# A change to a kernel

A Trainium2 kernel in raw Bass. Each change is traced through the code before it is run; then its result is given, and at the end why.

## The inputs

From the reference program:

~~~python
kernel_name = 'mk_flamingo_gated_d1_seqx_r8_8587a5'
~~~

The reference program's inputs, by name, type and shape:

~~~text
x: float32 [16, 256, 128]
ctx_1024: float32 [16, 1601, 128]
g_xattn: float32 [1]
g_ffn: float32 [1]
L0_xattn_Wk: float32 [128, 128]
L0_xattn_Wv: float32 [128, 128]
L0_xattn_bv: float32 [128]
L0_xattn_Wq: float32 [128, 128]
L0_xattn_bq: float32 [128]
L0_xattn_Wo: float32 [128, 128]
L0_xattn_bo: float32 [128]
L0_ffn_router_w: float32 [8, 128]
L0_ffn_expert_gate: float32 [8, 128, 256]
L0_ffn_expert_up: float32 [8, 128, 256]
L0_ffn_expert_down: float32 [8, 256, 128]
L0_ffn_shared_gate: float32 [128, 256]
L0_ffn_shared_up: float32 [128, 256]
L0_ffn_shared_down: float32 [256, 128]
~~~

## The kernel

This version passes the check below. Parts that the changes do not touch are left out, as marked.

~~~python
import concourse.bass as bass
from concourse import mybir
from contextlib import ExitStack
F32 = mybir.dt.float32
F32R = mybir.dt.float32r
I32 = mybir.dt.int32
U32 = mybir.dt.uint32
ALU = mybir.AluOpType
ACT = mybir.ActivationFunctionType
AX = mybir.AxisListType
def flamingo_layer(nc, x, ctx_t, ctx_n, ctx_tail, gates, wq, wk, wv, wo_t, bq, bv, bo,
                   router_t, expert_gu, expert_down, shared_gu, shared_down, out):
    B, D, NK = ctx_t.shape
    T = x.shape[1] // 128
    NT = B * T
    E = router_t.shape[1]
    FF = expert_down.shape[1]
    FC = FF // 128
    BANK = 512
    KC = -(-NK // 128)
    KF = NK // 128
    KR = NK - KF * 128
    SB = -(-NK // BANK)
    NKP = NK + NK % 2
    HALF = 2 * BANK
    SCALE = float(D) ** -0.5
    EPS = 1e-5
    REGION = NT + 1
    NJ = NT + E - 1
    SPARE = NJ - NT
    ROWS = (E * REGION + SPARE) * 128
    SLOTS = -(-NJ // 4) * 4
    EARLY = 8
    DEPTH = 4
    assert D == 128 and T == 2 and SB == 4 and KC - KF == 1 and B % 2 == 0 and FC == 2 and EARLY % 2 == 0
    sorted_x = nc.dram_tensor("sorted_x", (ROWS, D), F32).ap()
    sorted_y = nc.dram_tensor("sorted_y", (NJ * 128, D), F32).ap()
    ctx = ExitStack()
    with ctx:
        def sb(name, shape, dt=F32):
            return ctx.enter_context(nc.sbuf_tensor(name, shape, dt))
        def pb(name, shape, dt=F32):
            return ctx.enter_context(nc.psum_tensor(name, shape, dt))
        X = sb("X", [128, B, T, D])
# ... lines 45 to 67 left out
        ones = sb("ones", [128, 128])
        zeros = sb("zeros", [128, 128])
        before = sb("before", [128, 128])
        powers = sb("powers", [128, 2, T])
# ... lines 72 to 89 left out
        top = sb("top", [128, 2, T])
# ... lines 91 to 93 left out
        seen = sb("seen", [128, T, E])
        place = sb("place", [128, T, E])
# ... lines 96 to 99 left out
        shift = sb("shift", [128, E])
        row_shift = sb("row_shift", [128, NT])
        row_of = sb("row_of", [128, NT], U32)
        e_top = sb("e_top", [128, T])
        score = sb("score", [128, T])
        xs = [sb(f"xs{i}", [128, T, D]) for i in range(2)]
        count_f = sb("count_f", [128, E])
# ... lines 107 to 133 left out
        ps_count = ps_q[:, 256 + 2 * T * E:256 + 2 * T * E + E]
# ... lines 135 to 148 left out
        S = {n: ctx.enter_context(nc.semaphore(n)) for n in names}
        def ring(name, n):
            return [ctx.enter_context(nc.semaphore(f"{name}{i}")) for i in range(n)]
        ctx_t_in = ring("ctx_t_in", 2)
        ctx_n_in = ring("ctx_n_in", 2)
        scattered = ring("scattered", 2)
# ... lines 155 to 157 left out
        block = ctx.enter_context(nc.Block())
        def wait(eng, name, count):
            if type(count) is int and count <= 0:
                return
            eng.wait_ge(S[name] if type(name) is str else name, count)
        def settle(eng):
            eng.sem_inc(S["settled"], 1)
        def over_batches(eng, step):
            def alone(b):
                step(b, b // 2, b % 2, lambda k: 0 <= b + k < B)
            for b in range(5):
                alone(b)
            with eng.Fori(2, B // 2 - 1) as i:
                step(2 * i + 1, i, 1, lambda k: True)
                step(2 * i + 2, i + 1, 0, lambda k: True)
            for b in range(B - 1, B + 3):
                alone(b)
        SEGMENTS = [(0, EARLY, 0, False), (EARLY, NJ, 0, True), (EARLY + NJ, NT - EARLY, EARLY, False)]
        def over_items(eng, count, step):
            def alone(m):
                step(m, m // DEPTH, m % DEPTH, lambda k: 0 <= m + k < count)
            looped = max(0, (count - 1) // DEPTH - 2)
            for m in range(2 * DEPTH):
                alone(m)
            if looped:
                with eng.Fori(2, 2 + looped) as i:
                    for k in range(DEPTH):
                        step(DEPTH * i + k, i, k, lambda n: True)
            for m in range(DEPTH * (2 + looped), count + 2):
                alone(m)
# ... lines 188 to 265 left out
        def _(pool):
# ... lines 267 to 292 left out
            def low_part(b, par):
                wait(pool, "ctx_hi_ready", b + 1)
                pool.tensor_tensor(ctx_lo[par][:, 0:NK], ctx_raw[par][:, 0:NK], ctx_hi[par][:, 0:NK].bitcast(F32),
                                   ALU.subtract).then_inc(S["ctx_lo_ready"], 1)
            def add_bias(b):
                wait(pool, "xn_ready", b + 1)
                settle(pool)
                pool.tensor_tensor(X[:, b, :, :], X[:, b, :, :],
                                   b_vo[:, :].rearrange("p (o d) -> p o d", o=1).to_broadcast([128, T, D]),
                                   ALU.add).then_inc(S["x_bias_ready"], 1)
            def scatter(b, half, par):
                wait(pool, "e_top_ready", b + 1)
                settle(pool)
                pool.tensor_scalar(e_top[:, :], e_top[:, :], 1.0, None, ALU.add).then_inc(S["score_part"], 1)
                wait(pool, "score_part", b + 1)
                pool.tensor_tensor(score[:, :], e_top[:, :], powers[:, 1, :], ALU.pow).then_inc(S["score_ready"], 1)
                wait(pool, "score_ready", b + 1)
                wait(pool, scattered[par], 16 * T * half)
                pool.tensor_tensor(xs[par][:, :, :], xn2[par][:, :, :],
                                   score[:, :].rearrange("p (t o) -> p t o", o=1).to_broadcast([128, T, D]),
# ... lines 313 to 319 left out
            def step(b, half, par, has):
                if has(-2):
                    reciprocal_std2(b - 2, par)
                if has(1):
                    reciprocal_std(b + 1, 1 - par)
                    low_part(b + 1, 1 - par)
                    add_bias(b + 1)
                if has(-3):
                    scatter(b - 3, half + (par - 3) // 2, 1 - par)
            reciprocal_std(0, 0)
            low_part(0, 0)
            pool.wait_ge(S["fold_ready"], 4)
            add_bias(0)
            over_batches(pool, step)
            pool.wait_ge(S["rows_final"], 1)
            for k in range(DEPTH):
                pool.wait_ge(y_sorted_out[k], 16 * len(range(k, NJ, DEPTH)))
# ... lines 337 to 341 left out
        def _(act):
# ... lines 343 to 348 left out
            def keep_xn_t(b):
                wait(act, "xt_done", b + 1)
                wait(act, "query_done", b)
                act.activation(xn_t[:, :], ps_q[:, 0:T * 128], ACT.Copy).then_inc(S["xt_ready"], 1)
            def query_high(b, par):
                wait(act, "query_done", b + 1)
                wait(act, "scores_done", 2 * SB * (b - 1))
                act.activation(q_hi[par][:, :], ps_q[:, T * 128:], ACT.Identity, bias=c_qk[:, 0:1]).then_inc(S["q_hi_ready"], 1)
# ... lines 357 to 363 left out
            def keep_turned(b, par, t, g):
                if t == 0:
                    wait(act, "pv_done", b - 1)
                wait(act, "turned_done", 4 * (T * b + t) + g + 1)
                act.activation(probs_t[par][:, 4 * g:4 * g + 4, t, :],
                               ps_t[0][:, :].rearrange("p (c q) -> p c q", c=4), ACT.Copy).then_inc(S["pt_act"], 1)
# ... lines 370 to 373 left out
            def keep_xn2_t(b):
                wait(act, "xn2_turned", b + 1)
                wait(act, "logits_done", b)
                act.activation(xn2_new[:, :], ps_q[:, 0:T * 128], ACT.Copy).then_inc(S["xn2_new_ready"], 1)
                act.activation(xn2_t[:, bass.ds(T * b, T), :], ps_q[:, 0:T * 128].rearrange("p (t q) -> p t q", t=T),
                               ACT.Copy).then_inc(S["xn2_t_ready"], 1)
            def exp_top(b, par):
                wait(act, "top_ready", b + 1)
                wait(act, "score_ready", b)
                act.activation(e_top[:, :], top[:, par, :], ACT.Exp, scale=-1.0).then_inc(S["e_top_ready"], 1)
            def step(b, half, par, has):
                if has(-1):
                    keep_turned(b - 1, 1 - par, 1, 0)
                    keep_turned(b - 1, 1 - par, 1, 2)
                if has(0):
                    exponentials(b, par, 0)
                if has(-3):
                    exp_top(b - 3, 1 - par)
                if has(1):
                    high_part(b + 1, half + (par + 1) // 2, 1 - par)
                if has(-2):
                    keep_xn2_t(b - 2)
                if has(0):
                    keep_turned(b, par, 0, 0)
                    keep_turned(b, par, 0, 2)
                if has(1):
                    keep_xn_t(b + 1)
                if has(0):
                    exponentials(b, par, 1)
                if has(1):
                    query_high(b + 1, 1 - par)
                if has(-1):
                    keep_o(b - 1)
            act.wait_ge(S["pad_ready"], 5)
            high_part(0, 0, 0)
            keep_xn_t(0)
            act.wait_ge(S["fold_ready"], 2)
            query_high(0, 0)
            over_batches(act, step)
            for base, count, _, _ in SEGMENTS:
                def item(m, group, k, has):
                    j = k % 2
                    if has(0):
                        wait(act, "gu_done", base + m + 1)
                        act.activation(silu[j][:, :], ps_gu[j][:, 0:FF], ACT.Silu).then_inc(S["silu_ready"], 1)
                    if has(-1):
                        wait(act, "hid_turned", base + m)
                        act.activation(hid_t[1 - j][:, :, :], ps_ht[1 - j][:, 0:FF].rearrange("p (c q) -> p c q", c=FC),
                                       ACT.Copy).then_inc(S["hid_t_ready"], 1)
                over_items(act, count, item)
        @block.vector
        def _(dve):
            for i in range(2):
                dve.memset(ctx_hi[i][:, NK:NKP].bitcast(F32), 0.0).then_inc(S["pad_ready"], 1)
                dve.memset(ctx_lo[i][:, NK:NKP].bitcast(F32), 0.0).then_inc(S["pad_ready"], 1)
            dve.memset(seen[:, :, :], 0.0).then_inc(S["pad_ready"], 1)
            def statistics(b, par):
                wait(dve, "stats_ready", b)
                settle(dve)
                for t in range(T):
                    last = dve.bn_stats(stats[:, t, :], X[:, b, t, :])
                last.then_inc(S["stats_part"], 1)
                wait(dve, "stats_part", b + 1)
                wait(dve, "xn_ready", b - 1)
                settle(dve)
                for t in range(T):
                    last = dve.bn_aggr(mv[:, par, t, :], stats[:, t, :])
                last.then_inc(S["stats_ready"], 1)
            def normalize(b, par):
                wait(dve, "rstd_ready", b + 1)
                wait(dve, "xt_done", b)
                for t in range(T):
                    last = dve.tensor_scalar(xn[:, t, :], X[:, b, t, :], mv[:, par, t, 0:1], rstd[:, par, t:t + 1],
                                             ALU.subtract, ALU.mult)
                last.then_inc(S["xn_ready"], 1)
            def part_max(b, t, k):
                tile = T * b + t
                lo, hi = ((0, HALF), (HALF, NK))[k]
                wait(dve, "scores_done", SB * tile + 2 * k + 2)
                dve.tensor_reduce(mx[:, t, k:k + 1], ps_s[:, lo:hi], AX.X, ALU.max, negate=True).then_inc(S["max_part"], 1)
                if k == 1:
                    wait(dve, "max_part", 2 * tile + 2)
                    dve.tensor_tensor(neg_max[:, t:t + 1], mx[:, t, 0:1], mx[:, t, 1:2], ALU.min).then_inc(S["neg_max_ready"], 1)
            def keep_turned(b, par, t, g):
                if t == 0:
                    wait(dve, "pv_done", b - 1)
                wait(dve, "turned_done", 4 * (T * b + t) + g + 1)
                if g == 1:
                    dve.tensor_copy(probs_t[par][:, 4:8, t, :], ps_t[1][:, :].rearrange("p (c q) -> p c q", c=4)).then_inc(S["pt_dve"], 1)
                else:
                    dve.tensor_copy(probs_t[par][0:KR, KF, t, :], ps_t[1][0:KR, 0:128]).then_inc(S["pt_dve"], 1)
            def query_low(b, par):
                wait(dve, "q_hi_ready", b + 1)
                dve.scalar_tensor_tensor(out=q_lo[par][:, :], in0=ps_q[:, T * 128:], scalar=c_qk[:, 0:1],
                                         in1=q_hi[par][:, :].bitcast(F32), op0=ALU.add, op1=ALU.subtract).then_inc(S["q_lo_ready"], 1)
            def result(b, par):
                wait(dve, "exp_done", 2 * T * b + 2 * T)
                wait(dve, "x2_ready", b)
                dve.tensor_tensor(den_sum[:, :], den[:, par, :, 0], den[:, par, :, 1], ALU.add).then_inc(S["den_part"], 1)
                wait(dve, "den_part", b + 1)
                dve.reciprocal(den_inv[:, :], den_sum[:, :]).then_inc(S["den_ready"], 1)
                wait(dve, "den_ready", b + 1)
                wait(dve, "proj_done", b + 1)
                wait(dve, "x_bias_ready", b + 1)
                for t in range(T):
                    last = dve.scalar_tensor_tensor(out=X[:, b, t, :], in0=ps_o[:, (T + t) * 128:(T + t + 1) * 128],
                                                    scalar=den_inv[:, t:t + 1], in1=X[:, b, t, :], op0=ALU.mult, op1=ALU.add)
                last.then_inc(S["x2_ready"], 1)
            def statistics2(b, par):
                wait(dve, "x2_ready", b + 1)
                wait(dve, "stats2_ready", b)
                settle(dve)
                for t in range(T):
                    last = dve.bn_stats(stats2[:, t, :], X[:, b, t, :])
                last.then_inc(S["stats2_part"], 1)
                wait(dve, "stats2_part", b + 1)
                wait(dve, "xn2_ready", b - 1)
                settle(dve)
                for t in range(T):
                    last = dve.bn_aggr(mv2[:, par, t, :], stats2[:, t, :])
                last.then_inc(S["stats2_ready"], 1)
            def normalize2(b, par):
                wait(dve, "rstd2_ready", b + 1)
                wait(dve, "xn2_turned", b - 1)
                wait(dve, "xs_ready", b - 1)
                for t in range(T):
                    last = dve.tensor_scalar(xn2[par][:, t, :], X[:, b, t, :], mv2[:, par, t, 0:1], rstd2[:, par, t:t + 1],
                                             ALU.subtract, ALU.mult)
                last.then_inc(S["xn2_ready"], 1)
            def bcast(v):
                return v.rearrange("p (t o) -> p t o", o=1).to_broadcast([128, T, E])
            def find_top(b, par):
                wait(dve, "logits_done", b + 1)
                wait(dve, "e_top_ready", b - 1)
                dve.tensor_reduce(top[:, par, :], ps_logit, AX.X, ALU.max).then_inc(S["top_ready"], 1)
                wait(dve, "top_ready", b + 1)
                wait(dve, "route_step", 3 * b)
                dve.tensor_tensor(tie[:, :, :], ps_logit, bcast(top[:, par, :]), ALU.is_equal).then_inc(S["route_step"], 1)
            def choose(b, par):
                wait(dve, "route_step", 3 * b + 1)
                dve.tensor_tensor(tie[:, :, :], tie[:, :, :], rank_f[:, :, :], ALU.mult).then_inc(S["route_step"], 1)
                wait(dve, "route_step", 3 * b + 2)
                dve.tensor_reduce(first[:, :], tie[:, :, :], AX.X, ALU.max).then_inc(S["route_step"], 1)
                wait(dve, "route_step", 3 * b + 3)
                dve.tensor_tensor(onehot[:, par, :, :], tie[:, :, :], bcast(first[:, :]), ALU.is_equal).then_inc(S["onehot_ready"], 1)
                wait(dve, "onehot_ready", b + 1)
                wait(dve, "seen_step", b)
                dve.tensor_tensor(seen[:, 1, :], seen[:, 0, :], onehot[:, par, 0, :], ALU.add).then_inc(S["seen_ready"], 1)
            def find_place(b, par):
                wait(dve, "places_done", b + 1)
                wait(dve, "xn2_t_ready", b + 2 if type(b) is not int else min(b + 2, B))
                dve.tensor_tensor(place[:, :, :], ps_place, region_f[:, :, :], ALU.add).then_inc(S["place_step"], 1)
                wait(dve, "place_step", 3 * b + 1)
                dve.tensor_tensor(place[:, :, :], place[:, :, :], onehot[:, par, :, :], ALU.mult).then_inc(S["place_step"], 1)
                wait(dve, "place_step", 3 * b + 2)
                dve.tensor_reduce(row_f[:, :], place[:, :, :], AX.X, ALU.add).then_inc(S["place_step"], 1)
                wait(dve, "place_step", 3 * b + 3)
                wait(dve, scattered[par], 16 * T * b_half(b))
                dve.tensor_copy(row_new[par][:, :], row_f[:, :]).then_inc(S["row_ready"], 1)
                dve.tensor_tensor(seen[:, 0, :], seen[:, 1, :], onehot[:, par, 1, :], ALU.add).then_inc(S["seen_step"], 1)
                wait(dve, "row_ready", b + 1)
                settle(dve)
                dve.tensor_copy(onehots[:, bass.ds(T * b, T), :], onehot[:, par, :, :]).then_inc(S["kept_rows"], 1)
                dve.tensor_copy(rows[:, bass.ds(T * b, T)], row_f[:, :]).then_inc(S["kept_rows"], 1)
            halves = {}
            def b_half(b):
                return halves["place"]
            def step(b, half, par, has):
                halves["place"] = half + (par - 3) // 2
                if has(0):
                    part_max(b, 0, 0)
                if has(-1):
                    keep_turned(b - 1, 1 - par, 1, 1)
                if has(0):
                    part_max(b, 0, 1)
                if has(-1):
                    keep_turned(b - 1, 1 - par, 1, 3)
                if has(-2):
                    normalize2(b - 2, par)
                if has(1):
                    statistics(b + 1, 1 - par)
                    normalize(b + 1, 1 - par)
                if has(0):
                    part_max(b, 1, 0)
                    keep_turned(b, par, 0, 1)
                if has(-3):
                    find_place(b - 3, 1 - par)
                if has(-2):
                    find_top(b - 2, par)
                if has(0):
                    part_max(b, 1, 1)
                    keep_turned(b, par, 0, 3)
                if has(-2):
                    choose(b - 2, par)
                if has(1):
                    query_low(b + 1, 1 - par)
                if has(-1):
                    result(b - 1, 1 - par)
                    statistics2(b - 1, 1 - par)
            dve.wait_ge(S["ld_x"], 16)
            statistics(0, 0)
            normalize(0, 0)
            dve.wait_ge(S["ld_w"], 16 * 9)
            dve.tensor_copy(b_v_cols[:, :], b_v[:, 0:1].to_broadcast([128, 128])).then_inc(S["bias_cols"], 1)
            dve.wait_ge(S["fold_done"], 1)
            dve.tensor_scalar(m_qk[:, :], ps_o[:, 0:128], SCALE, None, ALU.mult).then_inc(S["fold_ready"], 1)
            dve.tensor_scalar(c_qk[:, :], ps_o[:, 384:385], SCALE, None, ALU.mult).then_inc(S["fold_ready"], 1)
            dve.wait_ge(S["gates_ready"], 1)
# ... lines 582 to 589 left out
            dve.tensor_copy(slot_f[:, :, :], slot_i[:, :, :]).then_inc(S["rank_ready"], 1)
            dve.wait_ge(S["rank_ready"], 3)
            dve.wait_ge(S["ld_x_rest"], 16)
            over_batches(dve, step)
            steps = [0]
            def table(op):
                wait(dve, "table_step", steps[0])
                op().then_inc(S["table_step"], 1)
                steps[0] += 1
            def by_slot(v):
                return v.to_broadcast([128, SLOTS, E])
            def by_expert(v):
                return v.rearrange("p (o e) -> p o e", o=1).to_broadcast([128, SLOTS, E])
            def slots(v):
                return v.rearrange("p (j o) -> p j o", o=1)
            def tables():
                dve.wait_ge(S["counted"], 1)
                dve.tensor_copy(count_i[:, :], ps_count).then_inc(S["table_ready"], 1)
                table(lambda: dve.tensor_copy(count_f[:, :], ps_count))
                table(lambda: dve.scalar_tensor_tensor(out=past[:, :, :], in0=by_slot(slot_f[:, :, :]), scalar=128.0,
                                                       in1=by_expert(count_f[:, :]), op0=ALU.mult, op1=ALU.is_lt))
                table(lambda: dve.tensor_reduce(tiles[:, :], past[:, :, :].rearrange("p j e -> p e j"), AX.X, ALU.add))
                table(lambda: dve.tensor_copy(tiles_end[:, 0:1], tiles[:, 0:1]))
                for e in range(1, E):
                    table(lambda: dve.tensor_tensor(tiles_end[:, e:e + 1], tiles_end[:, e - 1:e], tiles[:, e:e + 1], ALU.add))
                table(lambda: dve.tensor_tensor(past[:, :, :], by_slot(slot_f[:, :, :]), by_expert(tiles_end[:, :]), ALU.is_ge))
                table(lambda: dve.tensor_reduce(slot_expert[:, :], past[:, :, :], AX.X, ALU.add))
                table(lambda: dve.tensor_tensor(past[:, :, :], past[:, :, :], by_expert(tiles[:, :]), ALU.mult))
                table(lambda: dve.tensor_reduce(slot_base[:, :], past[:, :, :], AX.X, ALU.add))
                table(lambda: dve.scalar_tensor_tensor(out=slot_tile[:, :], in0=slot_expert[:, :], scalar=float(REGION),
                                                       in1=slot_base[:, :], op0=ALU.mult, op1=ALU.subtract))
                table(lambda: dve.tensor_tensor(slot_tile[:, :], slot_tile[:, :], slot_f[:, :, :].rearrange("p j o -> p (j o)"), ALU.add))
                table(lambda: dve.tensor_scalar(slot_expert[:, :], slot_expert[:, :], float(E - 1), None, ALU.min))
                dve.wait_ge(S["table_step"], steps[0])
                dve.tensor_copy(slot_tile_i[:, :], slot_tile[:, :]).then_inc(S["table_ready"], 1)
                dve.tensor_copy(slot_weight_i[:, :], slot_expert[:, :]).then_inc(S["table_ready"], 1)
            def result_rows():
                dve.wait_ge(S["kept_rows"], 2 * B)
                table(lambda: dve.tensor_tensor(shift[:, :], tiles_end[:, :], tiles[:, :], ALU.subtract))
                table(lambda: dve.scalar_tensor_tensor(out=shift[:, :], in0=shift[:, :], scalar=128.0, in1=region_f[:, 0, :],
                                                       op0=ALU.mult, op1=ALU.subtract))
                table(lambda: dve.tensor_tensor(onehots[:, :, :], onehots[:, :, :],
                                                shift[:, :].rearrange("p (o e) -> p o e", o=1).to_broadcast([128, NT, E]), ALU.mult))
                table(lambda: dve.tensor_reduce(row_shift[:, :], onehots[:, :, :], AX.X, ALU.add))
                table(lambda: dve.tensor_tensor(rows[:, :], rows[:, :], row_shift[:, :], ALU.add))
                dve.wait_ge(S["table_step"], steps[0])
                dve.tensor_copy(row_of[:, :], rows[:, :]).then_inc(S["rows_final"], 1)
            x_tiles = X[:, :, :, :].rearrange("p b t d -> p (b t) d")
            def stage_shared(n, tile, j, used):
                wait(dve, "gu_done", used)
                settle(dve)
                dve.tensor_copy(x_stage[j][:, :], xn2_t[:, tile, :]).then_inc(S["x_staged"], 1)
            def stage_sorted(m, j, used):
                wait(dve, "gu_done", used)
                wait(dve, "xs_turned", m + 1)
                dve.tensor_copy(x_stage[j][:, :], ps_x[j][:, 0:128]).then_inc(S["x_staged"], 1)
            def add_experts(n, par, pair):
                wait(dve, gathered[par], 16 * (pair + 1))
                wait(dve, "y_kept", NJ + n + 1)
                settle(dve)
                dve.scalar_tensor_tensor(out=x_tiles[:, n, :], in0=y_token[:, n, :], scalar=g_tanh[:, 1:2],
                                         in1=x_tiles[:, n, :], op0=ALU.mult, op1=ALU.add).then_inc(S["out_ready"], 1)
            def feed_forward(base, count, tile0, experts, finish):
                def item(m, group, k, has):
                    j = k % 2
                    if has(1):
                        if experts:
                            stage_sorted(m + 1, 1 - j, base + m)
                        else:
                            stage_shared(base + m + 1, tile0 + m + 1, 1 - j, base + m)
                    if has(0):
                        wait(dve, "silu_ready", base + m + 1)
                        dve.tensor_tensor(hid[j][:, :], ps_gu[j][:, FF:2 * FF], silu[j][:, :], ALU.mult).then_inc(S["hid_ready"], 1)
                    if has(-2):
                        wait(dve, "down_done", base + m - 1)
                        if experts:
                            wait(dve, y_sorted_out[(k - 2) % DEPTH], 16 * (group + (k - 2) // DEPTH))
                            dve.tensor_copy(y_sorted[(k - 2) % DEPTH][:, :], ps_y[j][:, 0:D]).then_inc(S["y_kept"], 1)
                        else:
                            settle(dve)
                            dve.scalar_tensor_tensor(out=x_tiles[:, tile0 + m - 2, :], in0=ps_y[j][:, 0:D], scalar=g_tanh[:, 1:2],
                                                     in1=x_tiles[:, tile0 + m - 2, :], op0=ALU.mult,
                                                     op1=ALU.add).then_inc(S["y_kept"], 1)
                    if finish and has(-2 * DEPTH):
                        add_experts(m - 2 * DEPTH, j, 2 * group - DEPTH + k // 2)
                if experts:
                    stage_sorted(0, 0, base)
                else:
                    stage_shared(base, tile0, 0, base)
                over_items(dve, count, item)
            feed_forward(*SEGMENTS[0], False)
            tables()
            feed_forward(*SEGMENTS[1], False)
            result_rows()
            feed_forward(*SEGMENTS[2], True)
            for n in range(NT - EARLY - 2 * DEPTH + 2, NT):
                add_experts(n, n % 2, n // 2)
        @block.tensor
        def _(pe):
# ... lines 689 to 694 left out
            def turn_x(b):
                wait(pe, "xn_ready", b + 1)
                wait(pe, "q_lo_ready", b)
                wait(pe, "route_step", 3 * (b - 3) + 1)
                for t in range(T):
                    last = pe.transpose(ps_q[:, t * 128:(t + 1) * 128], xn[:, t, :], ident[:, :])
                last.then_inc(S["xt_done"], 1)
            def query(b):
                wait(pe, "xt_ready", b + 1)
                pe.matmul(ps_q[:, T * 128:], m_qk[:, :], xn_t[:, :], start=True, stop=True).then_inc(S["query_done"], 1)
# ... lines 705 to 717 left out
            def turn_probs(b, t, g):
                tile = T * b + t
                if g % 2 == 0:
                    wait(pe, "exp_done", 2 * tile + g // 2 + 1)
                wait(pe, "pt_act" if g % 2 == 0 else "pt_dve", 2 * tile + g // 2)
                for c in range(4 * g, min(4 * g + 4, KC)):
                    n = min(128, NK - c * 128)
                    last = pe.transpose(ps_t[g % 2][0:n, (c % 4) * 128:(c % 4 + 1) * 128],
                                        probs[t][:, c * 128:c * 128 + n], ident[:, :])
                last.then_inc(S["turned_done"], 1)
            def weigh(b, half, par, chunks):
                tile = T * b + 1
                for c in chunks:
                    if c == 0:
                        wait(pe, ctx_n_in[par], 32 * half + 32)
                        wait(pe, "x2_ready", b)
                    if c % 4 == 0:
                        wait(pe, "pt_act" if c % 8 == 0 else "pt_dve", 2 * tile + c // 8 + 1)
                    n = min(128, NK - c * 128)
                    last = pe.matmul(ps_o[:, 0:T * 128], ctx_rows[par][0:n, c, :],
                                     probs_t[par][0:n, c, :, :].rearrange("p t q -> p (t q)"), start=(c == 0), stop=(c == KC - 1))
                if chunks[-1] == KC - 1:
                    last.then_inc(S["pv_done"], 1)
            def project(b):
                wait(pe, "o_ready", b + 1)
                for t in range(T):
                    last = pe.matmul(ps_o[:, (T + t) * 128:(T + t + 1) * 128], o_t[:, t * 128:(t + 1) * 128], w_vo[:, :],
                                     start=True, stop=True)
                last.then_inc(S["proj_done"], 1)
            def flat(v):
                return v.rearrange("p t e -> p (t e)")
            def places(b, par):
                wait(pe, "seen_ready", b + 1)
                pe.matmul(flat(ps_place), ones[:, :], flat(seen[:, :, :]), start=True, stop=False)
                pe.matmul(flat(ps_place), before[:, :], flat(onehot[:, par, :, :]), start=False, stop=True).then_inc(S["places_done"], 1)
            def turn_xn2(b, par):
                wait(pe, "xn2_ready", b + 1)
                for t in range(T):
                    last = pe.transpose(ps_q[:, t * 128:(t + 1) * 128], xn2[par][:, t, :], ident[:, :])
                last.then_inc(S["xn2_turned"], 1)
            def logits(b):
                wait(pe, "xn2_new_ready", b + 1)
                wait(pe, "xn2_t_ready", b + 1)
                wait(pe, "place_step", 3 * (b - 1) + 1)
                for t in range(T):
                    last = pe.matmul(ps_logit[:, t, :], xn2_new[:, t * 128:(t + 1) * 128], w_router[:, :], start=True, stop=True)
                last.then_inc(S["logits_done"], 1)
            def step(b, half, par, has):
                earlier = half + (par - 1) // 2
                for k in range(SB):
                    if has(0):
                        scores(b, par, 0, k)
                    if has(-1):
                        turn_probs(b - 1, 1, k)
                if has(-1):
                    weigh(b - 1, earlier, 1 - par, range(0, 7))
                if has(-3):
                    places(b - 3, 1 - par)
                if has(-2):
                    turn_xn2(b - 2, par)
                for k in range(SB):
                    if has(0):
                        scores(b, par, 1, k)
                        turn_probs(b, 0, k)
                    if k == 1 and has(-2):
                        logits(b - 2)
                if has(1):
                    turn_x(b + 1)
                if has(-1):
                    weigh(b - 1, earlier, 1 - par, range(7, 10))
                if has(1):
                    query(b + 1)
                if has(-1):
                    weigh(b - 1, earlier, 1 - par, range(10, KC))
                    project(b - 1)
            pe.wait_ge(S["matrix_ready"], 3)
            turn_x(0)
            pe.wait_ge(S["fold_ready"], 4)
            query(0)
            over_batches(pe, step)
            pe.wait_ge(S["seen_step"], B)
            pe.matmul(ps_count, ones[:, :], seen[:, 0, :], start=True, stop=True).then_inc(S["counted"], 1)
            pe.wait_ge(S["ld_ffn"], 16 * (3 + E))
            def turn_sorted(base, m, k, group):
                wait(pe, x_sorted_in[k], 16 * group + 16)
                wait(pe, "x_staged", base + m - 1)
                pe.transpose(ps_x[k % 2][:, 0:128], x_sorted[k][:, :], ident[:, :]).then_inc(S["xs_turned"], 1)
            expert_of = {n: pe.alloc_register(f"expert_of{n}") for n in range(-2, DEPTH)}
            for n in range(DEPTH):
                pe.reg_mov(expert_of[n], 0)
            for base, count, _, experts in SEGMENTS:
                def weights(k):
                    return pe.snap(expert_of[k], min_val=0, max_val=E - 1) if experts else E
                def item(m, group, k, has):
                    j = k % 2
                    if experts and has(1):
                        turn_sorted(base, m + 1, (k + 1) % DEPTH, group + (k + 1) // DEPTH)
                    if experts and k == 0:
                        for n in (-2, -1):
                            pe.reg_mov(expert_of[n], expert_of[n + DEPTH])
                        if has(0):
                            pe.load([expert_of[n] for n in range(DEPTH)], slot_weight_i[0:1, bass.ds(m, DEPTH)])
                    if has(0):
                        e = weights(k)
                        wait(pe, "x_staged", base + m + 1)
                        wait(pe, "hid_ready", base + m - 1)
                        if experts:
                            settle(pe)
                        pe.matmul(ps_gu[j], x_stage[j][:, :], w_gu[:, bass.ds(e * 2 * FF, 2 * FF)],
                                  start=True, stop=True).then_inc(S["gu_done"], 1)
                    if has(-1):
                        wait(pe, "hid_ready", base + m)
                        for c in range(FC):
                            last = pe.transpose(ps_ht[1 - j][:, c * 128:(c + 1) * 128], hid[1 - j][:, c * 128:(c + 1) * 128], ident[:, :])
                        last.then_inc(S["hid_turned"], 1)
                    if has(-2):
                        e = weights(k - 2)
                        wait(pe, "hid_t_ready", base + m - 1)
                        wait(pe, "y_kept", base + m - 3 if type(m) is not int or m > 2 else base)
                        if experts:
                            settle(pe)
                        for c in range(FC):
                            last = pe.matmul(ps_y[j][:, 0:D], hid_t[j][:, c, :], w_down[:, bass.ds((e * FC + c) * D, D)],
                                             start=(c == 0), stop=(c == FC - 1))
                        last.then_inc(S["down_done"], 1)
                if experts:
                    pe.wait_ge(S["table_ready"], 3)
                    turn_sorted(base, 0, 0, 0)
                over_items(pe, count, item)
def kernel(**inputs):
    import numpy as np
# ... lines 849 to 852 left out
    B, NK, D = ctx.shape
# ... lines 854 to 870 left out
    args = [nc.dram_tensor(k, v.shape, mybir.dt.from_np(v.dtype), kind="ExternalInput").ap() for k, v in arrays.items()]
    out = nc.dram_tensor("out", g["x"].shape, F32, kind="ExternalOutput").ap()
# ... lines 873 to 875 left out
~~~

## The check

Each version is built for the chip and then run in the instruction-level simulator with its race detector on. The run must end, and the outputs must be finite and agree with the reference within bounds. A version can fail by a data race, a semaphore race, a deadlock, NaN or inf, wrong values, a read of memory that it has not written, or a refusal by the build. The simulator fills memory that was never written with NaN and refuses most reads of bytes that still belong to an earlier tile. The race detector takes semaphore waits and drains, with what follows from them, as order. Queue order serves between TensorE's matmuls and transposes, except in the row-tile case below; on another engine it does not order a compute instruction's write after an earlier compute instruction's read, whatever the distance. It also counts as data races, when nothing orders them, two engines on one PSUM bank and 32-partition quadrant, reads included; two matmuls from different row tiles of one tiling mode into one bank and quadrant; and two Pool instructions in which different Q7 cores both read or both write the same 16 partitions, the cores being counted from each operand's start partition. A wait on an engine's compute instruction covers its earlier compute instructions. Most reads of SBUF or PSUM bytes last written under another tensor's name are refused, padding included.

## Change 1, to the kernel above

~~~diff
--- before.py
+++ after.py
@@ -30,7 +30,7 @@
     SPARE = NJ - NT
     ROWS = (E * REGION + SPARE) * 128
     SLOTS = -(-NJ // 4) * 4
-    EARLY = 8
+    EARLY = 12
     DEPTH = 4
     assert D == 128 and T == 2 and SB == 4 and KC - KF == 1 and B % 2 == 0 and FC == 2 and EARLY % 2 == 0
     sorted_x = nc.dram_tensor("sorted_x", (ROWS, D), F32).ap()
@@ -100,7 +100,7 @@
         shift = sb("shift", [128, E])
         row_shift = sb("row_shift", [128, NT])
         row_of = sb("row_of", [128, NT], U32)
-        e_top = sb("e_top", [128, T])
+        e_top = sb("e_top", [128, 2, T])
         score = sb("score", [128, T])
         xs = [sb(f"xs{i}", [128, T, D]) for i in range(2)]
         count_f = sb("count_f", [128, E])
@@ -162,7 +162,7 @@
             eng.wait_ge(S[name] if type(name) is str else name, count)
         def settle(eng):
             eng.sem_inc(S["settled"], 1)
-        def over_batches(eng, step):
+        def over_batches(eng, step, behind):
             def alone(b):
                 step(b, b // 2, b % 2, lambda k: 0 <= b + k < B)
             for b in range(5):
@@ -170,7 +170,7 @@
             with eng.Fori(2, B // 2 - 1) as i:
                 step(2 * i + 1, i, 1, lambda k: True)
                 step(2 * i + 2, i + 1, 0, lambda k: True)
-            for b in range(B - 1, B + 3):
+            for b in range(B - 1, B + behind):
                 alone(b)
         SEGMENTS = [(0, EARLY, 0, False), (EARLY, NJ, 0, True), (EARLY + NJ, NT - EARLY, EARLY, False)]
         def over_items(eng, count, step):
@@ -303,9 +303,9 @@
             def scatter(b, half, par):
                 wait(pool, "e_top_ready", b + 1)
                 settle(pool)
-                pool.tensor_scalar(e_top[:, :], e_top[:, :], 1.0, None, ALU.add).then_inc(S["score_part"], 1)
+                pool.tensor_scalar(e_top[:, par, :], e_top[:, par, :], 1.0, None, ALU.add).then_inc(S["score_part"], 1)
                 wait(pool, "score_part", b + 1)
-                pool.tensor_tensor(score[:, :], e_top[:, :], powers[:, 1, :], ALU.pow).then_inc(S["score_ready"], 1)
+                pool.tensor_tensor(score[:, :], e_top[:, par, :], powers[:, 1, :], ALU.pow).then_inc(S["score_ready"], 1)
                 wait(pool, "score_ready", b + 1)
                 wait(pool, scattered[par], 16 * T * half)
                 pool.tensor_tensor(xs[par][:, :, :], xn2[par][:, :, :],
@@ -330,7 +330,7 @@
             low_part(0, 0)
             pool.wait_ge(S["fold_ready"], 4)
             add_bias(0)
-            over_batches(pool, step)
+            over_batches(pool, step, 3)
             pool.wait_ge(S["rows_final"], 1)
             for k in range(DEPTH):
                 pool.wait_ge(y_sorted_out[k], 16 * len(range(k, NJ, DEPTH)))
@@ -379,8 +379,8 @@
                                ACT.Copy).then_inc(S["xn2_t_ready"], 1)
             def exp_top(b, par):
                 wait(act, "top_ready", b + 1)
-                wait(act, "score_ready", b)
-                act.activation(e_top[:, :], top[:, par, :], ACT.Exp, scale=-1.0).then_inc(S["e_top_ready"], 1)
+                wait(act, "score_ready", b - 1)
+                act.activation(e_top[:, par, :], top[:, par, :], ACT.Exp, scale=-1.0).then_inc(S["e_top_ready"], 1)
             def step(b, half, par, has):
                 if has(-1):
                     keep_turned(b - 1, 1 - par, 1, 0)
@@ -409,7 +409,13 @@
             keep_xn_t(0)
             act.wait_ge(S["fold_ready"], 2)
             query_high(0, 0)
-            over_batches(act, step)
+            over_batches(act, step, 1)
+            def finish(m):
+                if m == 4:
+                    keep_xn2_t(B - 1)
+                elif m == 6:
+                    exp_top(B - 2, 0)
+                    exp_top(B - 1, 1)
             for base, count, _, _ in SEGMENTS:
                 def item(m, group, k, has):
                     j = k % 2
@@ -420,6 +426,8 @@
                         wait(act, "hid_turned", base + m)
                         act.activation(hid_t[1 - j][:, :, :], ps_ht[1 - j][:, 0:FF].rearrange("p (c q) -> p c q", c=FC),
                                        ACT.Copy).then_inc(S["hid_t_ready"], 1)
+                    if base == 0:
+                        finish(m)
                 over_items(act, count, item)
         @block.vector
         def _(dve):
@@ -519,10 +527,11 @@
                 wait(dve, "onehot_ready", b + 1)
                 wait(dve, "seen_step", b)
                 dve.tensor_tensor(seen[:, 1, :], seen[:, 0, :], onehot[:, par, 0, :], ALU.add).then_inc(S["seen_ready"], 1)
-            def find_place(b, par):
+            def add_region(b):
                 wait(dve, "places_done", b + 1)
                 wait(dve, "xn2_t_ready", b + 2 if type(b) is not int else min(b + 2, B))
                 dve.tensor_tensor(place[:, :, :], ps_place, region_f[:, :, :], ALU.add).then_inc(S["place_step"], 1)
+            def find_place(b, par):
                 wait(dve, "place_step", 3 * b + 1)
                 dve.tensor_tensor(place[:, :, :], place[:, :, :], onehot[:, par, :, :], ALU.mult).then_inc(S["place_step"], 1)
                 wait(dve, "place_step", 3 * b + 2)
@@ -540,8 +549,12 @@
                 return halves["place"]
             def step(b, half, par, has):
                 halves["place"] = half + (par - 3) // 2
+                if has(-2):
+                    result(b - 2, par)
                 if has(0):
                     part_max(b, 0, 0)
+                if has(-2):
+                    statistics2(b - 2, par)
                 if has(-1):
                     keep_turned(b - 1, 1 - par, 1, 1)
                 if has(0):
@@ -553,6 +566,8 @@
                 if has(1):
                     statistics(b + 1, 1 - par)
                     normalize(b + 1, 1 - par)
+                if has(-3):
+                    add_region(b - 3)
                 if has(0):
                     part_max(b, 1, 0)
                     keep_turned(b, par, 0, 1)
@@ -567,9 +582,6 @@
                     choose(b - 2, par)
                 if has(1):
                     query_low(b + 1, 1 - par)
-                if has(-1):
-                    result(b - 1, 1 - par)
-                    statistics2(b - 1, 1 - par)
             dve.wait_ge(S["ld_x"], 16)
             statistics(0, 0)
             normalize(0, 0)
@@ -590,7 +602,7 @@
             dve.tensor_copy(slot_f[:, :, :], slot_i[:, :, :]).then_inc(S["rank_ready"], 1)
             dve.wait_ge(S["rank_ready"], 3)
             dve.wait_ge(S["ld_x_rest"], 16)
-            over_batches(dve, step)
+            over_batches(dve, step, 1)
             steps = [0]
             def table(op):
                 wait(dve, "table_step", steps[0])
@@ -602,18 +614,21 @@
                 return v.rearrange("p (o e) -> p o e", o=1).to_broadcast([128, SLOTS, E])
             def slots(v):
                 return v.rearrange("p (j o) -> p j o", o=1)
-            def tables():
+            def count_tiles():
                 dve.wait_ge(S["counted"], 1)
                 dve.tensor_copy(count_i[:, :], ps_count).then_inc(S["table_ready"], 1)
                 table(lambda: dve.tensor_copy(count_f[:, :], ps_count))
                 table(lambda: dve.scalar_tensor_tensor(out=past[:, :, :], in0=by_slot(slot_f[:, :, :]), scalar=128.0,
                                                        in1=by_expert(count_f[:, :]), op0=ALU.mult, op1=ALU.is_lt))
                 table(lambda: dve.tensor_reduce(tiles[:, :], past[:, :, :].rearrange("p j e -> p e j"), AX.X, ALU.add))
+            def sum_tiles():
                 table(lambda: dve.tensor_copy(tiles_end[:, 0:1], tiles[:, 0:1]))
                 for e in range(1, E):
                     table(lambda: dve.tensor_tensor(tiles_end[:, e:e + 1], tiles_end[:, e - 1:e], tiles[:, e:e + 1], ALU.add))
+            def find_experts():
                 table(lambda: dve.tensor_tensor(past[:, :, :], by_slot(slot_f[:, :, :]), by_expert(tiles_end[:, :]), ALU.is_ge))
                 table(lambda: dve.tensor_reduce(slot_expert[:, :], past[:, :, :], AX.X, ALU.add))
+            def find_tiles():
                 table(lambda: dve.tensor_tensor(past[:, :, :], past[:, :, :], by_expert(tiles[:, :]), ALU.mult))
                 table(lambda: dve.tensor_reduce(slot_base[:, :], past[:, :, :], AX.X, ALU.add))
                 table(lambda: dve.scalar_tensor_tensor(out=slot_tile[:, :], in0=slot_expert[:, :], scalar=float(REGION),
@@ -623,17 +638,45 @@
                 dve.wait_ge(S["table_step"], steps[0])
                 dve.tensor_copy(slot_tile_i[:, :], slot_tile[:, :]).then_inc(S["table_ready"], 1)
                 dve.tensor_copy(slot_weight_i[:, :], slot_expert[:, :]).then_inc(S["table_ready"], 1)
-            def result_rows():
+            def shift_rows():
                 dve.wait_ge(S["kept_rows"], 2 * B)
                 table(lambda: dve.tensor_tensor(shift[:, :], tiles_end[:, :], tiles[:, :], ALU.subtract))
                 table(lambda: dve.scalar_tensor_tensor(out=shift[:, :], in0=shift[:, :], scalar=128.0, in1=region_f[:, 0, :],
                                                        op0=ALU.mult, op1=ALU.subtract))
                 table(lambda: dve.tensor_tensor(onehots[:, :, :], onehots[:, :, :],
                                                 shift[:, :].rearrange("p (o e) -> p o e", o=1).to_broadcast([128, NT, E]), ALU.mult))
+            def find_rows():
                 table(lambda: dve.tensor_reduce(row_shift[:, :], onehots[:, :, :], AX.X, ALU.add))
                 table(lambda: dve.tensor_tensor(rows[:, :], rows[:, :], row_shift[:, :], ALU.add))
                 dve.wait_ge(S["table_step"], steps[0])
                 dve.tensor_copy(row_of[:, :], rows[:, :]).then_inc(S["rows_final"], 1)
+            def finish(m):
+                if m == 1:
+                    result(B - 1, 1)
+                    statistics2(B - 1, 1)
+                elif m == 2:
+                    add_region(B - 2)
+                    find_place(B - 2, 0)
+                elif m == 3:
+                    normalize2(B - 1, 1)
+                elif m == 5:
+                    find_top(B - 1, 1)
+                    choose(B - 1, 1)
+                elif m == 7:
+                    add_region(B - 1)
+                    find_place(B - 1, 1)
+                elif m == 8:
+                    count_tiles()
+                elif m == 9:
+                    sum_tiles()
+                elif m == 10:
+                    find_experts()
+                elif m == 11:
+                    find_tiles()
+                elif m == 12:
+                    shift_rows()
+                elif m == 13:
+                    find_rows()
             x_tiles = X[:, :, :, :].rearrange("p b t d -> p (b t) d")
             def stage_shared(n, tile, j, used):
                 wait(dve, "gu_done", used)
@@ -649,17 +692,17 @@
                 settle(dve)
                 dve.scalar_tensor_tensor(out=x_tiles[:, n, :], in0=y_token[:, n, :], scalar=g_tanh[:, 1:2],
                                          in1=x_tiles[:, n, :], op0=ALU.mult, op1=ALU.add).then_inc(S["out_ready"], 1)
-            def feed_forward(base, count, tile0, experts, finish):
+            def feed_forward(base, count, tile0, experts, adds):
                 def item(m, group, k, has):
                     j = k % 2
-                    if has(1):
-                        if experts:
-                            stage_sorted(m + 1, 1 - j, base + m)
-                        else:
-                            stage_shared(base + m + 1, tile0 + m + 1, 1 - j, base + m)
                     if has(0):
                         wait(dve, "silu_ready", base + m + 1)
                         dve.tensor_tensor(hid[j][:, :], ps_gu[j][:, FF:2 * FF], silu[j][:, :], ALU.mult).then_inc(S["hid_ready"], 1)
+                    if has(2):
+                        if experts:
+                            stage_sorted(m + 2, j, base + m + 1)
+                        else:
+                            stage_shared(base + m + 2, tile0 + m + 2, j, base + m + 1)
                     if has(-2):
                         wait(dve, "down_done", base + m - 1)
                         if experts:
@@ -670,17 +713,18 @@
                             dve.scalar_tensor_tensor(out=x_tiles[:, tile0 + m - 2, :], in0=ps_y[j][:, 0:D], scalar=g_tanh[:, 1:2],
                                                      in1=x_tiles[:, tile0 + m - 2, :], op0=ALU.mult,
                                                      op1=ALU.add).then_inc(S["y_kept"], 1)
-                    if finish and has(-2 * DEPTH):
+                    if base == 0:
+                        finish(m)
+                    if adds and has(-2 * DEPTH):
                         add_experts(m - 2 * DEPTH, j, 2 * group - DEPTH + k // 2)
-                if experts:
-                    stage_sorted(0, 0, base)
-                else:
-                    stage_shared(base, tile0, 0, base)
+                for m in range(2):
+                    if experts:
+                        stage_sorted(m, m, base)
+                    else:
+                        stage_shared(base + m, tile0 + m, m, base)
                 over_items(dve, count, item)
             feed_forward(*SEGMENTS[0], False)
-            tables()
             feed_forward(*SEGMENTS[1], False)
-            result_rows()
             feed_forward(*SEGMENTS[2], True)
             for n in range(NT - EARLY - 2 * DEPTH + 2, NT):
                 add_experts(n, n % 2, n // 2)
@@ -767,6 +811,8 @@
                 for k in range(SB):
                     if has(0):
                         scores(b, par, 0, k)
+                    if k == 0 and has(-2):
+                        project(b - 2)
                     if has(-1):
                         turn_probs(b - 1, 1, k)
                 if has(-1):
@@ -781,22 +827,33 @@
                         turn_probs(b, 0, k)
                     if k == 1 and has(-2):
                         logits(b - 2)
+                if has(-1):
+                    weigh(b - 1, earlier, 1 - par, range(7, 10))
                 if has(1):
                     turn_x(b + 1)
                 if has(-1):
-                    weigh(b - 1, earlier, 1 - par, range(7, 10))
+                    weigh(b - 1, earlier, 1 - par, range(10, KC))
                 if has(1):
                     query(b + 1)
-                if has(-1):
-                    weigh(b - 1, earlier, 1 - par, range(10, KC))
-                    project(b - 1)
             pe.wait_ge(S["matrix_ready"], 3)
             turn_x(0)
             pe.wait_ge(S["fold_ready"], 4)
             query(0)
-            over_batches(pe, step)
-            pe.wait_ge(S["seen_step"], B)
-            pe.matmul(ps_count, ones[:, :], seen[:, 0, :], start=True, stop=True).then_inc(S["counted"], 1)
+            over_batches(pe, step, 1)
+            def finish(m):
+                if m == 0:
+                    project(B - 1)
+                elif m == 1:
+                    places(B - 2, 0)
+                elif m == 3:
+                    turn_xn2(B - 1, 1)
+                elif m == 4:
+                    logits(B - 1)
+                elif m == 6:
+                    places(B - 1, 1)
+                elif m == 8:
+                    pe.wait_ge(S["seen_step"], B)
+                    pe.matmul(ps_count, ones[:, :], seen[:, 0, :], start=True, stop=True).then_inc(S["counted"], 1)
             pe.wait_ge(S["ld_ffn"], 16 * (3 + E))
             def turn_sorted(base, m, k, group):
                 wait(pe, x_sorted_in[k], 16 * group + 16)
@@ -810,8 +867,6 @@
                     return pe.snap(expert_of[k], min_val=0, max_val=E - 1) if experts else E
                 def item(m, group, k, has):
                     j = k % 2
-                    if experts and has(1):
-                        turn_sorted(base, m + 1, (k + 1) % DEPTH, group + (k + 1) // DEPTH)
                     if experts and k == 0:
                         for n in (-2, -1):
                             pe.reg_mov(expert_of[n], expert_of[n + DEPTH])
@@ -830,6 +885,8 @@
                         for c in range(FC):
                             last = pe.transpose(ps_ht[1 - j][:, c * 128:(c + 1) * 128], hid[1 - j][:, c * 128:(c + 1) * 128], ident[:, :])
                         last.then_inc(S["hid_turned"], 1)
+                    if experts and has(2):
+                        turn_sorted(base, m + 2, (k + 2) % DEPTH, group + (k + 2) // DEPTH)
                     if has(-2):
                         e = weights(k - 2)
                         wait(pe, "hid_t_ready", base + m - 1)
@@ -840,9 +897,12 @@
                             last = pe.matmul(ps_y[j][:, 0:D], hid_t[j][:, c, :], w_down[:, bass.ds((e * FC + c) * D, D)],
                                              start=(c == 0), stop=(c == FC - 1))
                         last.then_inc(S["down_done"], 1)
+                    if base == 0:
+                        finish(m)
                 if experts:
                     pe.wait_ge(S["table_ready"], 3)
-                    turn_sorted(base, 0, 0, 0)
+                    for m in range(2):
+                        turn_sorted(base, m, m, 0)
                 over_items(pe, count, item)
 def kernel(**inputs):
     import numpy as np
~~~

### Trace

1. Hunks in the diff's order.
 - `EARLY` goes from 8 to 12, so the segments become (0,12), (12,NJ) and (12+NJ,NT-12).
 - `e_top` gains a parity axis.
 - `over_batches` takes `behind`. The last `alone` step is B+2 for Pool and B for ACT, DVE and PE.
 - Pool `scatter` indexes `e_top[:, par, :]`.
 - ACT `exp_top` waits for `score_ready` at b-1. ACT gets a `finish(m)` with keep_xn2_t(B-1) at 4 and exp_top(B-2), exp_top(B-1) at 6.
 - DVE `find_place` is split. `add_region` takes the `places_done` and `xn2_t_ready` waits and now runs before part_max(b,1,0).
 - DVE `result` and `statistics2` move to the start of the next step.
 - The tables are split into pieces that run in `finish`. `halves` is not touched there.
 - Staging runs two items ahead (`x_stage`, `ps_x`).
 - PE `project` moves to the next step and `query` after the last `weigh`. PE gets a `finish(m)`. `turn_sorted` runs two ahead.

2. Is `e_top` legal and ordered? It adds 8 bytes per partition. exp_top(b) writes half b%2, last read by the pow of batch b-2. `score_ready` ≥ b-1 covers batches 0..b-2. Pool and ACT both pass `1 - par` at has(-3), so the halves match. This closes on `wait(act, "score_ready", b - 1)`.

3. Does moving `result` expose `den`? At step b, result(b-2) reads den[:, par], which exponentials(b, par) will presumably rewrite; that function is partly left out. `neg_max_ready` for batch b is incremented on DVE after result(b-2), and a wait on it would cover the earlier DVE reads. Whether exponentials waits on it is not printed, so the verdict does not rest on this.

4. Is `ps_o` safe in the loop? At PE step b, project(b-2) waits `o_ready` ≥ b-1, which keep_o(b-2) gives in ACT step b-1. weigh(b-1) at c=0 waits `x2_ready` ≥ b-1, which is result(b-2), at the head of DVE step b. That result waits `proj_done` ≥ b-1, issued on PE before that weigh. There is no cycle, and PE does not touch the bank during DVE's read.

5. Does the earlier `add_region` lock up in a middle step? Take b=6, add_region(3).
 - It waits `places_done` ≥ 4. PE places(3) comes after weigh(5, 0..6), whose turned copies are DVE's for chunks 4 to 6, already issued, and ACT's for chunks 0 to 3, at the head of its step 6.
 - It waits `xn2_t_ready` ≥ 5, that is keep_xn2_t(4).
 - That needs turn_xn2(4) in PE step 6, which needs normalize2(4), earlier in DVE step 6.
 - logits(4) then waits `place_step` ≥ 3*3+1 = 10, which add_region(3) supplies. The loop closes without a cycle.

6. What remains after step b=B? DVE has done result(B-2), normalize2(B-2), add_region(B-3), find_place(B-3), find_top(B-2) and choose(B-2). ACT has done keep_xn2_t(B-2) and exp_top(B-3). PE has done turn_xn2(B-2), logits(B-2), places(B-3) and the last weigh(B-1). All the rest appears in the three `finish` functions, each piece once.

7. Are the `finish` calls reached? Segment 0 has count 12, so looped = max(0, 11//4-2) = 0. The items are m=0..7, then 8..13, all Python integers, so each branch is taken once.

8. The items by hand.
 - Item 0: PE gu(0) waits `x_staged` ≥ 1, given before the loop. DVE computes hid(0) and stages item 2 after `gu_done` ≥ 1. PE ends with project(B-1), after keep_o(B-1) from ACT step B.
 - Item 1: DVE computes hid(1), stages item 3, then issues result(B-1) (`proj_done` ≥ B, met) and statistics2(B-1). PE issues places(B-2) with `seen_ready` ≥ B-1, met by choose(B-2).
 - Item 2: DVE computes hid(2) after silu(2), stages item 4, and keeps y(0) after `down_done` ≥ 1. PE item 2 supplies that after `hid_t_ready` ≥ 1. Then `finish(2)` calls `add_region(B - 2)`.

9. What does add_region(B-2) wait for? `places_done` ≥ B-1 is met. The next line is `wait(dve, "xn2_t_ready", b + 2 if type(b) is not int else min(b + 2, B))`. With b = B-2 an integer, min(B, B) = B. The printed increment is one per `keep_xn2_t`. After ACT step B the batches 0..B-2 are kept, so the count is B-1. The wait needs keep_xn2_t(B-1).

10. Can keep_xn2_t(B-1) run while DVE stands there?
 - On ACT it is at m == 4, and starts with `wait(act, "xn2_turned", b + 1)`, which is ≥ B.
 - The B-th increment is from `turn_xn2(B - 1, 1)` on PE at m == 3, which waits `xn2_ready` ≥ B.
 - The B-th `xn2_ready` comes from `normalize2(B - 1, 1)`, on DVE at m == 3.
 - DVE runs its stream in order and is held at m == 2, so normalize2(B-1) is never issued.
 The cycle is DVE m=2, ACT m=4, PE m=3, DVE m=3. Formerly find_place(B-2) ran in step B+1 after normalize2(B-1) of the same step, so the same count was reachable. Here the order is reversed, and no timing helps.

11. Could Pool break the cycle? Its step B+1 runs reciprocal_std2(B-1), which supplies `rstd2_ready`. That signal only lets normalize2(B-1) pass once issued; it does not increment `xn2_t_ready`.

12. Another place: `b_half` in `finish`. `halves["place"]` was last set at step B as B/2 + (0-3)//2 = B/2-2. Both find_place(B-2) and find_place(B-1) need B/2-1. The wait on `scattered[par]` is therefore one scatter short, and `row_new` could be overwritten under the DMA of batch B-4 or B-3. This is a likely race, but find_place(B-2) stands behind the blocked add_region(B-2) and is never reached.

13. Other remaining places. The tail range starts at NT-12-8+2 = NT-18, which is non-negative only for B ≥ 9. Segment 0 stages tiles up to 11, batch 5; `xn2_t_ready` ≥ B-1 was waited in step B, which covers it for B ≥ 7. The PSUM aliases of ps_gu, ps_ht, ps_y and ps_x are left out, so nothing is concluded there.

14. Weighing. The short `scattered` wait is a fault of order, but it lies after the blocked wait in DVE's stream. The circular wait at DVE item 2 is certain on every schedule and for every permitted B. The steady loop showed no earlier fault. The forecast is a hang: DVE waits for `xn2_t_ready` = B while the count stays at B-1.

Verdict before the run: it deadlocks (chance of passing: 3 in 100).

### Result

The version deadlocked.

~~~text
DeadlockException: Deadlock detected!
simulate(): machine quiescent with 14 timeline(s) still parked — deadlock:
  Core 0: ACT waits for PE, PE waits for DVE, DVE waits for ACT.
  The program has branches, so an instruction said to be still to come may never run.
  Core 0: ACT is stuck at I-1507 (Activation, kernel.py:424): gu_done (Sem169) is 4 and must be >= 5. PE I-4293 (Matmult, kernel.py:881) would add 1, but comes 3 instructions after I-4289, where PE is stuck; 38 more instructions would add to it.
  Core 0: PE is stuck at I-4289 (Matmult, kernel.py:800): xn2_ready (Sem144) is 15 and must be >= 16. DVE I-2636 (TensorScalarPtr, kernel.py:508) would add 1, but comes 16 instructions after I-2611, where DVE is 
~~~

## Trying a fix

Steps 9 and 10 found it: DVE I-2636 is `normalize2(B - 1, 1)`, which PE I-4289 needs for `xn2_ready` 16. The cut message blocks DVE at I-2611, by step 9 `add_region(B - 2)`. Its wait must exclude the unturned batch. Step 12's short `scattered` count is mended too.

~~~diff
--- before.py
+++ after.py
@@ -530,5 +530,5 @@
             def add_region(b):
                 wait(dve, "places_done", b + 1)
-                wait(dve, "xn2_t_ready", b + 2 if type(b) is not int else min(b + 2, B))
+                wait(dve, "xn2_t_ready", b + 2 if type(b) is not int or b < B - 2 else b + 1)
                 dve.tensor_tensor(place[:, :, :], ps_place, region_f[:, :, :], ALU.add).then_inc(S["place_step"], 1)
             def find_place(b, par):
@@ -652,4 +652,5 @@
                 dve.tensor_copy(row_of[:, :], rows[:, :]).then_inc(S["rows_final"], 1)
             def finish(m):
+                halves["place"] = B // 2 - 1
                 if m == 1:
                     result(B - 1, 1)
~~~

`add_region(B - 2)` now asks for B-1, already kept. PE's last `turn_xn2` waits for `normalize2`, later on DVE, so its write follows the `ps_place` read. `add_region(B - 1)` still asks for B. The `scattered` waits need batches B-4 and B-3, which Pool issues by step B. The hidden risk is a PSUM alias in left-out lines, or a race in the later items; a pass is more likely. Chance of passing: 82 in 100.

The patched version passed the check.

The run confirms that the hang is gone and that the later items run clean in the simulator; it was not run on a chip. The patch cures the fault: `add_region(B - 2)` no longer asks for a copy that follows it, and no overlap and no part of the change is given up. Both hunks ran together, so the pass does not prove that the `halves["place"]` line was needed. The feared PSUM alias rested on left-out lines, and no such race showed.

## Why change 1 failed

The deciding rule comes from the code: each engine meets its waits in stream order, so a wait may not count an increment that depends on a later instruction of the same engine.

The same `min(b + 2, B)` stood in the passing kernel, where `find_place(B - 2)` followed `normalize2(B - 1)` within step B+1. The semaphore cycle lies in the program itself, so a chip would hang too; not run there.

The trace in hindsight. The forecast of a hang was right, and steps 9 and 10 decided it. B is 16 by the inputs and by the result, so the doubts in step 13 (B ≥ 9 and B ≥ 7) close. ACT was held by `gu_done` before reaching the `xn2_turned` wait quoted in step 10; the cycle is unchanged. Step 12's second fault is real in the arithmetic: `halves["place"]` stays at 16/2 - 2 = 6 where 7 is needed. No run showed it alone: it lay behind the hang, and the patched version sets `B // 2 - 1` at the head of `finish`, which serves both batches B-2 and B-1. Step 3 left exponentials open, and step 13 left the PSUM aliases open; the patched version passed with both untouched.

To carry over. When the last trips of a pipelined loop are unrolled by hand into another loop, recompute every clamped look-ahead wait and saved loop variable for those trips. Check that the awaited increment does not depend on an instruction placed later on the waiting engine.
